# A change to a kernel

A Trainium2 kernel in raw Bass. Each change is traced through the code before it is run; then its result is given, and at the end why.

## The inputs

The reference program's inputs, by name, type and shape:

~~~text
L0_attn_x: float32 [2, 2048, 256]
L0_attn_means: float32 [8, 256]
L0_attn_prompt_weight: float32 [16, 256]
L0_attn_x_proj_weight: float32 [64, 256]
L0_attn_dt_projs_weight: float32 [256, 32]
L0_attn_dt_projs_bias: float32 [256]
L0_attn_A_logs: float32 [256, 16]
L0_attn_Ds: float32 [256]
L0_ffn_w_gate: float32 [256, 8]
L0_ffn_w1: float32 [8, 256, 512]
L0_ffn_w3: float32 [8, 256, 512]
L0_ffn_w2: float32 [8, 512, 256]
~~~

## The kernel

This version passes the check below. Parts that the changes do not touch are left out, as marked.

~~~python
from contextlib import ExitStack
import concourse.bass as bass
from concourse import mybir
F32 = mybir.dt.float32
U32 = mybir.dt.uint32
I32 = mybir.dt.int32
ALU = mybir.AluOpType
ACT = mybir.ActivationFunctionType
AX = mybir.AxisListType.X
P = 128
BATCH, LEN, D = 2, 2048, 256
TOK = BATCH * LEN
NT = TOK // P
KC = D // P
NB = 8
NS, DTR = 16, 32
NX = DTR + 2 * NS
E, H = 8, 512
HC = H // P
ROWW = D + 2
FT = (2 * TOK) // P + E - 1
FTP = FT + 1
CH = 512
NCH = TOK // CH
CPB = LEN // CH
TPC = CH // P
DG = 32
G = D // DG
NH = 4
RING = 4
SPI = 10
TURNS = NCH - 1
EPS_LN, EPS_NORM = 1e-5, 1e-12
BIG = 3.0e38
UNIT_OF_STEP = {0: 0, 1: 1, 2: 2, 3: 3, 5: 4, 6: 5, 7: 6, 8: 7}
ADDS = []
for _s in range(SPI):
    if UNIT_OF_STEP.get(_s) in (3, 4, 5, 6):
        ADDS.append(("scan", UNIT_OF_STEP[_s] - 3))
    ADDS.append(("expert", _s))
APT = len(ADDS)
SETUP_STORES = NCH + 1
def added(turn, kind, n):
    return 16 * (APT * turn + ADDS.index((kind, n)) + 1)
def program(nc, x_in, means_in, prompt_in, xproj_in, dtw_in, dtb_in, alog_in, ds_in, gate_in, w1_in, w3_in, w2_in, out):
    with ExitStack() as ctx:
        def sb(name, shape, dt=F32):
            return ctx.enter_context(nc.sbuf_tensor(name, shape, dt))
        def sem(name):
            return ctx.enter_context(nc.semaphore(name))
        def dram(name, shape):
            return nc.dram_tensor(name, shape, F32, kind="Internal").ap()
        xs_d = dram("xs_d", [TOK, ROWW])
        xe_d = dram("xe_d", [FTP * P, ROWW])
        bc_d = dram("bc_d", [NCH, 2 * NS, CH])
        dd_d = dram("dd_d", [NCH * D, 2 * CH])
        acc_d = dram("acc_d", [TOK + P, D])
        ring = sb("ring", [P, RING, NH, CH])
        bc = sb("bc", [P, 2, 2, NH, CH])
        late = sb("late", [P, 2 * 2 * CH + 2 * TPC * D])
        dd = late[:, 0:2048].rearrange("p (s r c) -> p s r c", s=2, r=2)
        w1 = sb("w1", [P, E * KC * H])
        w3 = sb("w3", [P, E * KC * H])
        w2x = sb("w2x", [P, NT * ROWW])
        w2 = w2x[:, 0:E * HC * D]
        row = w2x[:, :].rearrange("p (t c) -> p t c", c=ROWW)
        row_u = row.bitcast(U32)
        ya = late[:, 2048:3072].rearrange("p (t c) -> p t c", t=TPC)
        yb = late[:, 3072:4096].rearrange("p (t c) -> p t c", t=TPC)
        idb = sb("idb", [P, TPC], U32)
# ... lines 71 to 77 left out
        meta = sb("meta", [P, SPI, 2])
# ... lines 79 to 84 left out
        ye = pool[:, 2560:3072].rearrange("p (s c) -> p s c", s=2)
# ... lines 86 to 91 left out
        over = pool[0:NB, 4616:5128]
# ... lines 93 to 107 left out
        def cut(n, parts=P):
            r = room[0] if room[0][1] + n <= room[0][2] else room[1]
            a = r[1]
            r[1] += n
            assert r[1] <= r[2]
            return r[0][0:parts, a:a + n]
        xnT = cut(2 * KC * CH).rearrange("p (s k c) -> p s k c", s=2, k=KC)
        lg = cut(NT * 16).rearrange("p (t c) -> p t c", c=16)
        pad = cut(ROWW)
        dsb = cut(D)
        ones = cut(2 * NB * NT)
        tri = cut(P)
# ... lines 120 to 168 left out
        def ps(name, cols):
            return ctx.enter_context(nc.psum_tensor(name, [P, cols], F32))
        pb = ps("pb", 1024)
        fa = [ps("fa0", 512), ps("fa1", 512)]
        fb = [ps("fb0", 512), ps("fb1", 512)]
        pt = ps("pt", 512)
        py = ps("py", 512)
        names = """passed x_in0 x_in1 const_in gate_in2 pad_ready pad_put w13_in w2_in ln_stats ln_sd ln_rows ln_tr ln_ev
        ln_mm acc_ready acc_put rows_added pool_const dve_const small_tr small_cp cp_mm cp_ready norm_sq norm_sqrt
        norm_ready sqrt_v sqrt_done chain masks_ready ranks_ready gap_ready exp_gap probs_ready pos_ready
        ffn_pos_ready pool_step xs_put0 xs_put1 xe_put1 xe_put2 aneg_exp
        xs_in pr_tr pr_ut pr_os pr_x pr_xd pr_dp pr_ab pr_ex pr_ln pr_de pr_du bc_put dd_put pr_ids
        bc_in dd_in0 dd_in1 exp_done dbu_done scan_done keep_done h_ready hc_done sum_done y1_done ytr_done
        ya_done yb_done idb_done
        xr_in0 xr_in1 xtr_done xt_done a_done b_done tanh_done s1_done silu_done htr_done ht_done w2_done ye_done
        out_put""".split()
        S = {n: sem(n) for n in names}
        x_sem = [S["x_in0"], S["x_in1"]]
        dd_in = [S["dd_in0"], S["dd_in1"]]
        xr_in = [S["xr_in0"], S["xr_in1"]]
        rows_added = S["rows_added"]
        block = ctx.enter_context(nc.Block())
        def apart(eng):
            eng.sem_inc(S["passed"], 1)
        def unit_index(chunk, g):
            return chunk * G + g
        @block.sync
        def _(sp):
# ... lines 197 to 199 left out
            with sp.Fori(1, NCH // 2) as i:
                for h in range(2):
                    sp.wait_ge(x_sem[h], 16 * i)
                    apart(sp)
                    sp.dma_start(xin[:, bass.ds(8 * i + 4 * h, TPC), :],
                                 x_v[bass.ds(2 * i + h, 1), :, :, :].rearrange("o p j d -> (o p) j d")).then_inc(x_sem[h], 16)
            sp.wait_ge(S["pad_ready"], 3)
            sp.dma_start(xe_d.rearrange("(t p) c -> p t c", p=P),
                         pad.rearrange("p (o c) -> p o c", o=1).to_broadcast([P, FTP, ROWW])).then_inc(S["pad_put"], 16)
            sp.dma_start(acc_d[TOK:TOK + P, :], pad[:, 0:D]).then_inc(S["acc_put"], 16)
            with sp.Fori(0, E) as e:
                for w, src in ((w1, w1_in), (w3, w3_in)):
                    sp.dma_start(w[:, bass.ds(e * (KC * H), KC * H)].rearrange("p (k h) -> p k h", k=KC),
                                 src[bass.ds(e, 1), :, :].rearrange("o (k p) h -> (o p) k h", p=P)).then_inc(S["w13_in"], 16)
            acc_v = acc_d[0:TOK, :].rearrange("(q j p) d -> q p j d", p=P, j=TPC)
            for q in range(NCH):
                sp.wait_ge(S["acc_ready"], q + 1)
                sp.dma_start(acc_v[q], xin[:, TPC * q:TPC * q + TPC, :]).then_inc(S["acc_put"], 16)
            xs_v = xs_d.rearrange("(q j p) c -> q p j c", p=P, j=TPC)
            def load_sorted(c):
                sp.wait_ge(S[f"xs_put{c // CPB}"], 16 * NT // BATCH)
                if c == 0:
                    sp.wait_ge(S["acc_ready"], NCH)
                else:
                    sp.wait_ge(S["pr_tr"], c)
                    sp.wait_ge(S["pr_ids"], c)
                sp.dma_start(xsr, xs_v[c]).then_inc(S["xs_in"], 16)
            def store_dd(c):
                for h in range(KC):
                    sp.wait_ge(S["pr_du"], KC * c + h + 1)
                    sp.dma_start(dd_d[D * c + P * h:D * c + P * h + P, :],
                                 ddst.rearrange("p k c -> p (k c)")).then_inc(S["dd_put"], 16)
            def load_dd(c, g):
                if not (isinstance(c, int) and c == 0 and g < 2):
                    sp.wait_ge(S["exp_done"], unit_index(c, g) - 1)
                    apart(sp)
                    sp.wait_ge(S["dbu_done"], 2 * (unit_index(c, g) - 1))
                apart(sp)
                for q in range(P // DG):
                    sp.dma_start(dd[DG * q:DG * q + DG, g % 2, :, :].rearrange("p k c -> p (k c)"),
                                 dd_d[bass.ds(unit_index(c, g) * DG, DG), :]).then_inc(dd_in[g % 2], 16)
            def load_bc(c, parity):
                for q in range(P // DG):
                    for r in range(2):
                        n = r * NS + NH * q
                        src = bc_d[bass.ds(c, 1), n:n + NH, :].rearrange("o n c -> o (n c)").to_broadcast([DG, NH * CH])
                        sp.dma_start(bc[DG * q:DG * q + DG, parity, r, :, :] if isinstance(parity, int) else
                                     bc[DG * q:DG * q + DG, bass.ds(parity, 1), r, :, :], src).then_inc(S["bc_in"], 16)
# ... lines 248 to 271 left out
            def load_tile(j, parity, slot):
                v = xe_v[bass.ds(j, 1), :, :].rearrange("o p c -> (o p) c")
                sp.dma_start(xr[:, parity, :], v[:, 0:D]).then_inc(xr_in[parity], 16)
                sp.dma_start(meta[:, slot, :], v[:, D:ROWW]).then_inc(xr_in[parity], 16)
# ... lines 276 to 293 left out
                    sp.wait_ge(S["xtr_done"], j)
                    apart(sp)
                    load_tile(j + 1, s % 2, (s + 2) % SPI)
            sp.wait_ge(rows_added, 16 * (APT * TURNS + 1 + TPC))
            sp.dma_start(out.rearrange("b (p r) d -> (b p) (r d)", p=P // BATCH),
                         acc_d[0:TOK, :].rearrange("(p r) d -> p (r d)", p=P)).then_inc(S["out_put"], 16)
            sp.wait_ge(S["bc_in"], 128 * (NCH + 1))
            sp.wait_ge(S["out_put"], 16)
        @block.gpsimd
        def _(po):
            po.memset(ident[:, :], 0.0).then_inc(S["pool_step"], 1)
# ... lines 305 to 309 left out
            for q in range(P // DG):
                po.affine_select(out=fold[:, :], in_=fold[:, :], compare_op=ALU.not_equal, fill=1.0, base=-DG * q,
                                 pattern=[[-1, DG]], channel_multiplier=1).then_inc(S["pool_step"], 1)
                po.wait_ge(S["pool_step"], 4 + q)
            po.affine_select(out=tri, in_=tri, compare_op=ALU.is_gt, fill=0.0, base=0,
                             pattern=[[1, P]], channel_multiplier=-1).then_inc(S["pool_const"], 1)
            po.iota(row_u.bitcast(I32)[:, :, D:D + 1], [[P, NT], [0, 1]], base=0, channel_multiplier=1).then_inc(S["pool_const"], 1)
            po.iota(pad.bitcast(I32)[:, D:D + 1], [[0, 1]], base=TOK, channel_multiplier=1).then_inc(S["pad_ready"], 1)
            po.iota(km8, [[1, NB]], base=-NB, channel_multiplier=0, allow_small_or_imprecise_dtypes=True).then_inc(S["pool_const"], 1)
            po.iota(jt, [[1, FTP]], base=0, channel_multiplier=0, allow_small_or_imprecise_dtypes=True).then_inc(S["pool_const"], 1)
            po.iota(c512, [[CH, NCH]], base=0, channel_multiplier=0, allow_small_or_imprecise_dtypes=True).then_inc(S["pool_const"], 1)
            po.iota(iota512[:, :], [[1, CH]], base=0, channel_multiplier=0, allow_small_or_imprecise_dtypes=True).then_inc(S["pool_const"], 1)
            def scatter(dst, index, t, done):
                po.indirect_dma_start(dst[:, :], bass.IndirectOffsetOnAxis(ap=index[:, t:t + 1], axis=0),
                                      row[:, t, :], None).then_inc(done, 16)
            po.wait_ge(S["pos_ready"], 1)
            po.wait_ge(S["probs_ready"], 1)
            po.wait_ge(S["ln_rows"], NT)
            po.wait_ge(S["pool_const"], 3)
            for t in range(NT):
                scatter(xs_d, pos_a, t, S[f"xs_put{t // (NT // BATCH)}"])
            po.wait_ge(S["ffn_pos_ready"], 1)
            po.wait_ge(S["pad_put"], 16)
            for t in range(NT):
                scatter(xe_d, pos_1, t, S["xe_put1"])
            po.wait_ge(S["xe_put1"], 16 * NT)
            po.wait_ge(S["xs_put0"], 16 * NT // BATCH)
            po.wait_ge(S["xs_put1"], 16 * NT // BATCH)
            po.tensor_copy(row[:, :, D + 1], prob2[:, :]).then_inc(S["pool_const"], 1)
            po.wait_ge(S["pool_const"], 8)
            for t in range(NT):
                scatter(xe_d, pos_2, t, S["xe_put2"])
            def add_rows(index, value, before):
                po.wait_ge(rows_added, before)
                apart(po)
                po.indirect_dma_start(acc_d[:, :], bass.IndirectOffsetOnAxis(ap=index, axis=0), value, None,
                                      compute_op=ALU.add).then_inc(rows_added, 16)
            def add_expert(j, slot, parity, before):
                po.wait_ge(S["ye_done"], j + 1)
                add_rows(meta.bitcast(U32)[:, slot, 0:1], ye[:, parity, :], before)
            def add_scan(c, n, before):
                po.wait_ge(S["yb_done"], c + 1)
                add_rows(idb[:, n:n + 1], yb[:, n, :], before)
            po.wait_ge(S["acc_put"], 16 * SETUP_STORES)
            with po.Fori(0, TURNS) as i:
                for s in range(SPI):
                    k = UNIT_OF_STEP.get(s)
                    if k is not None:
# ... lines 358 to 361 left out
                        r = ring[:, k % RING, :, :].rearrange("p n c -> p (n c)")
                        po.tensor_tensor(r, r, c_rows, ALU.mult).then_inc(S["hc_done"], 1)
                        if k in (3, 4, 5, 6):
                            add_scan(i, k - 3, added(i, "scan", k - 3) - 16)
                    add_expert(SPI * i + s, s, s % 2, added(i, "expert", s) - 16)
            last = 16 * APT * TURNS
            add_expert(FT - 1, (FT - 1) % SPI, (FT - 1) % 2, last)
            for n in range(TPC):
                add_scan(NCH - 1, n, last + 16 * (n + 1))
            po.wait_ge(rows_added, last + 16 * (1 + TPC))
        @block.scalar
        def _(ac):
            n_const = 0
# ... lines 375 to 387 left out
            ac.activation(mrec, msum, ACT.Sqrt).then_inc(S["norm_sqrt"], 1)
            ac.wait_ge(S["small_tr"], 1)
            ac.copy(xprojT[:, :, :].rearrange("p k c -> p (k c)"), pt[:, 0:128]).then_inc(S["small_cp"], 1)
            ac.copy(wg[:, :, 0:NB], pt[:, 128:144].rearrange("p (k r) -> p k r", k=KC)).then_inc(S["small_cp"], 1)
            ac.copy(mT, pt[:, 144:160].rearrange("p (k r) -> p k r", k=KC)).then_inc(S["small_cp"], 1)
            ac.copy(pT, pt[:, 160:192].rearrange("p (k r) -> p k r", k=KC)).then_inc(S["small_cp"], 1)
            ac.copy(dtwT[:, :], pt[0:DTR, 192:448]).then_inc(S["small_cp"], 1)
            ac.wait_ge(S["cp_mm"], 1)
            ac.wait_ge(S["dve_const"], 1)
            ac.copy(cpT[:, DTR + NS:NX], py[0:NB, 0:NS]).then_inc(S["cp_ready"], 1)
            with ac.Fori(0, NCH // 2) as i:
                for h in range(2):
                    q = 2 * i + h
                    ac.wait_ge(S["ln_stats"], q + 1)
                    ac.activation(sd, rt, ACT.Sqrt).then_inc(S["ln_sd"], 1)
                    ac.wait_ge(S["ln_tr"], q + 1)
                    ac.wait_ge(S["ln_mm"], 2 * i)
                    for k, src in enumerate((fa[h], fb[h])):
                        ac.copy(xnT[:, h, k, :], src[:, :]).then_inc(S["ln_ev"], 1)
            ac.wait_ge(S["sqrt_v"], 1)
            ac.activation(rn, var, ACT.Sqrt, scale=float(D)).then_inc(S["sqrt_done"], 1)
# ... lines 409 to 411 left out
            def prepare(c):
                ac.wait_ge(S["pr_tr"], c + 1)
                if c:
                    ac.wait_ge(S["pr_x"], c)
                    ac.wait_ge(S["pr_du"], KC * c)
                for k in range(KC):
                    ac.copy(ut[:, k, :], (fa[0], fb[0])[k][:, :]).then_inc(S["pr_ut"], 1)
                ac.wait_ge(S["pr_x"], c + 1)
                if c:
                    ac.wait_ge(S["bc_put"], 16 * c)
                    ac.wait_ge(S["pr_dp"], KC * c)
                ac.copy(xd[0:NX, :], fa[1][0:NX, :]).then_inc(S["pr_xd"], 1)
                ac.wait_ge(S["pr_xd"], c + 1)
                ac.dma_start(bc_d[c], xd[DTR:NX, :]).then_inc(S["bc_put"], 16)
                for h in range(KC):
                    n = KC * c + h
                    ac.wait_ge(S["pr_dp"], n + 1)
                    if n:
                        ac.wait_ge(S["pr_de"], n)
                    ac.activation(el, (fb[1], pt)[h][:, :], ACT.Abs).then_inc(S["pr_ab"], 1)
                    ac.wait_ge(S["pr_ab"], n + 1)
                    ac.activation(el, el, ACT.Exp, scale=-1.0).then_inc(S["pr_ex"], 1)
                    ac.wait_ge(S["pr_ex"], n + 1)
                    ac.activation(el, el, ACT.Ln, bias=1.0).then_inc(S["pr_ln"], 1)
            def exps(c, g):
                u = unit_index(c, g)
                ac.wait_ge(dd_in[g % 2], 64 * (c * (G // 2) + g // 2 + 1))
                if not (isinstance(c, int) and c == 0 and g < RING):
                    ac.wait_ge(S["sum_done"], u - RING + 1)
                for n in range(NH):
                    ins = ac.activation(ring[:, g % RING, n, :], dd[:, g % 2, 0, :], ACT.Exp,
                                        scale=aneg[:, NH * g + n:NH * g + n + 1])
                ins.then_inc(S["exp_done"], 1)
            def take_y(c, g, last=False):
                u = unit_index(c, g)
                ac.wait_ge(S["ytr_done"], u + 1)
                if not last:
                    ac.wait_ge(S["sum_done"], u + 2)
                if g == 0 and not (isinstance(c, int) and c == 0):
                    ac.wait_ge(S["yb_done"], c)
                ac.copy(ya[:, :, DG * g:DG * g + DG], py[:, 384:512].rearrange("p (j d) -> p j d", j=TPC)).then_inc(S["ya_done"], 1)
            def hand_over(c, before):
                ac.wait_ge(S["ya_done"], G * (c + 1))
                if before is not None:
                    ac.wait_ge(rows_added, before)
                ac.copy(idb[:, :], ids[:, bass.ds(c * TPC, TPC)]).then_inc(S["idb_done"], 1)
                ac.wait_ge(S["idb_done"], c + 1)
                ac.copy(yb[:, :, :].rearrange("p t c -> p (t c)"), ya[:, :, :].rearrange("p t c -> p (t c)")).then_inc(S["yb_done"], 1)
            def take_sum(c, g):
                u = unit_index(c, g)
                ac.wait_ge(S["sum_done"], u + 1)
                if not (isinstance(c, int) and c == 0 and g == 0):
                    ac.wait_ge(S["ytr_done"], u)
                ac.copy(y1[:, :], py[:, 256:384]).then_inc(S["y1_done"], 1)
            prepare(0)
            ac.wait_ge(S["aneg_exp"], 2)
            ac.wait_ge(S["acc_put"], 16 * SETUP_STORES)
            for k in range(G):
                exps(0, k)
                if k >= 3:
# ... lines 472 to 476 left out
            def evac_xt(j, parity):
                ac.wait_ge(S["xtr_done"], j + 1)
                ac.copy(xt[:, parity, :], pt[:, 0:D]).then_inc(S["xt_done"], 1)
            def tanh(j, parity):
                ac.wait_ge(S["a_done"], j + 1)
                ac.activation(sg[:, parity, :], fa[parity][:, :], ACT.Tanh, scale=0.5).then_inc(S["tanh_done"], 1)
            def evac_ht(j):
                ac.wait_ge(S["htr_done"], j + 1)
                ac.wait_ge(S["w2_done"], j)
                ac.copy(ht, pt[:, :]).then_inc(S["ht_done"], 1)
            def evac_y(j, parity, slot, before):
                ac.wait_ge(S["w2_done"], j + 1)
                ac.wait_ge(rows_added, before)
                ac.activation(ye[:, parity, :], py[:, 0:D], ACT.Copy, scale=meta[:, slot, 1:2]).then_inc(S["ye_done"], 1)
            evac_xt(0, 0)
            tanh(0, 0)
            evac_xt(1, 1)
            with ac.Fori(0, TURNS) as i:
                c = i + 1
                for s in range(SPI):
                    j = SPI * i + 1 + s
                    k = UNIT_OF_STEP.get(s)
                    ac.wait_ge(S["htr_done"], j - 1)
                    tanh(j, (s + 1) % 2)
                    evac_ht(j - 1)
                    if k is not None:
# ... lines 503 to 512 left out
                    if k is not None:
                        exps(c, k)
                    if k == 2:
                        hand_over(i, 16 * APT * i)
                    evac_y(j - 1, s % 2, s, added(i, "expert", s - 2) if s >= 2 else 16 * APT * i)
            evac_ht(FT - 1)
            evac_y(FT - 1, (FT - 1) % 2, (FT - 1) % SPI, added(TURNS - 1, "expert", SPI - 2))
            c = NCH - 1
            take_y(c, G - 3)
            take_sum(c, G - 2)
            take_y(c, G - 2)
            take_sum(c, G - 1)
            take_y(c, G - 1, last=True)
            hand_over(c, added(TURNS - 1, "scan", TPC - 1))
        @block.vector
        def _(ve):
            chained = [0]
            def link(ins, base=0):
                chained[0] += 1
                ins.then_inc(S["chain"], 1)
                ve.wait_ge(S["chain"], base + chained[0])
            ve.memset(pad[:, 0:D], 0.0).then_inc(S["pad_ready"], 1)
            ve.memset(pad[:, D + 1:ROWW], 0.0).then_inc(S["pad_ready"], 1)
            ve.memset(ones, 1.0)
            ve.memset(one_row[:, :], 1.0)
            ve.memset(state[:, :], 0.0)
# ... lines 539 to 542 left out
            ve.tensor_tensor_reduce(mjunk, mnat, mnat, 1.0, 0.0, ALU.mult, ALU.add, msum).then_inc(S["norm_sq"], 1)
# ... lines 544 to 548 left out
            LN_LINKS = 16
# ... lines 550 to 563 left out
                    ve.tensor_scalar(rt, mv[:, :, 1], EPS_LN, None, ALU.add).then_inc(S["ln_stats"], 1)
# ... lines 565 to 579 left out
            def over_k(v):
                return v.rearrange("p (t o) -> p t o", o=1).to_broadcast([P, NT, NB])
            def over_t(v):
                return v.rearrange("p (o k) -> p o k", o=1).to_broadcast([P, NT, NB])
            def first_largest(src, top, onehot):
                link(ve.tensor_reduce(top, src, AX, ALU.max))
                link(ve.tensor_tensor(eq, src, over_k(top), ALU.is_equal))
                link(ve.tensor_tensor(eq, eq, over_t(km8), ALU.mult))
                link(ve.tensor_reduce(mn8, eq, AX, ALU.min))
                link(ve.tensor_tensor(onehot, over_t(km8), over_k(mn8), ALU.is_equal))
            ve.wait_ge(S["ln_mm"], NCH)
            ve.wait_ge(S["pool_const"], 7)
            link(ve.tensor_copy(lg.rearrange("p t c -> p (t c)"), py[:, :]))
            first_largest(lg[:, :, NB:2 * NB], m1, o1)
# ... lines 594 to 612 left out
            def tiles_last(v, kind):
                return v[:, 0:half].rearrange("p (b k i) -> p b k i", **by_i) if kind == 0 else \
                    v[:, half:2 * half].rearrange("p (k i) -> p k i", k=NB)
# ... lines 616 to 657 left out
            before_acc = chained[0]
            with ve.Fori(0, NCH) as q:
                x_q = xin[:, bass.ds(TPC * q, TPC), :]
                ve.wait_ge(S["acc_ready"], q)
                link(ve.tensor_tensor(skip, row[:, bass.ds(TPC * q, TPC), 0:D],
                                      dsb.rearrange("p (o d) -> p o d", o=1).to_broadcast([P, TPC, D]), ALU.mult), q)
                ve.tensor_tensor(x_q, x_q, skip, ALU.add).then_inc(S["acc_ready"], 1)
            assert chained[0] - before_acc == 1
            chained[0] = before_acc + NCH
            ve.wait_ge(S["aneg_exp"], 1)
            ve.tensor_scalar(aneg[:, :], aneg[:, :], -1.0, None, ALU.mult).then_inc(S["aneg_exp"], 1)
            def cluster_rows(c):
                if c:
                    ve.wait_ge(S["pr_x"], c)
                link(ve.tensor_scalar(over, iota512[:, :], hi_c[:, c:c + 1], None, ALU.is_ge))
                ve.scalar_tensor_tensor(osort, iota512[:, :], lo_c[:, c:c + 1], over, ALU.is_ge, ALU.subtract).then_inc(S["pr_os"], 1)
            def prepare(c):
                ve.wait_ge(S["xs_in"], 16 * (c + 1))
                ve.tensor_copy(ids[:, TPC * c:TPC * c + TPC], xsr.bitcast(U32)[:, :, D]).then_inc(S["pr_ids"], 1)
                for h in range(KC):
                    n = KC * c + h
                    ve.wait_ge(S["pr_ln"], n + 1)
                    if n:
                        ve.wait_ge(S["dd_put"], 16 * n)
                    ve.scalar_tensor_tensor(ddst[:, 0, :], (fb[1], pt)[h][:, :], 0.0, el, ALU.max, ALU.add).then_inc(S["pr_de"], 1)
                    ve.wait_ge(S["pr_de"], n + 1)
                    ve.wait_ge(S["pr_ut"], KC * (c + 1))
                    ve.tensor_tensor(ddst[:, 1, :], ddst[:, 0, :], ut[:, h, :], ALU.mult).then_inc(S["pr_du"], 1)
            def unit(c, g, parity):
                u = unit_index(c, g)
                ve.wait_ge(dd_in[g % 2], 64 * (c * (G // 2) + g // 2 + 1))
                for half2 in range(2):
                    b_rows = bc[:, parity, 0, 2 * half2:2 * half2 + 2, :] if isinstance(parity, int) else \
                        bc[:, bass.ds(parity, 1), 0, 2 * half2:2 * half2 + 2, :].rearrange("p o n c -> p (o n) c")
                    if not (isinstance(c, int) and c == 0 and g == 0 and half2 == 0):
                        ve.wait_ge(S["scan_done"], 4 * u + 2 * half2)
                    ve.tensor_tensor(pb[:, :].rearrange("p (n c) -> p n c", n=2),
                                     dd[:, g % 2, 1, :].rearrange("p (o c) -> p o c", o=1).to_broadcast([P, 2, CH]),
                                     b_rows, ALU.mult).then_inc(S["dbu_done"], 1)
                    ve.wait_ge(S["dbu_done"], 2 * u + half2 + 1)
                    if half2 == 0:
                        ve.wait_ge(S["exp_done"], u + 1)
                    for m in range(2):
                        n = 2 * half2 + m
                        r = ring[:, g % RING, n, :]
                        ve.tensor_tensor_scan(r, r, pb[:, CH * m:CH * m + CH], state[:, NH * g + n:NH * g + n + 1],
                                              ALU.mult, ALU.add).then_inc(S["scan_done"], 1)
                ve.wait_ge(S["scan_done"], 4 * u + 4)
                ve.tensor_copy(state[:, NH * g:NH * g + NH], ring[:, g % RING, :, CH - 1]).then_inc(S["h_ready"], 1)
# ... lines 707 to 718 left out
            def silu(j, parity):
                ve.wait_ge(S["tanh_done"], j + 1)
                s = sg[:, parity, :]
                ve.scalar_tensor_tensor(s, s, 1.0, fa[parity][:, :], ALU.add, ALU.mult).then_inc(S["s1_done"], 1)
                ve.wait_ge(S["s1_done"], j + 1)
                ve.wait_ge(S["b_done"], j + 1)
                ve.scalar_tensor_tensor(s, s, 0.5, fb[parity][:, :], ALU.mult, ALU.mult).then_inc(S["silu_done"], 1)
# ... lines 726 to 734 left out
                    k = UNIT_OF_STEP.get(s)
                    if k is not None:
                        unit(c, k, (i + 1) % 2)
        @block.tensor
        def _(pe):
            pe.wait_ge(S["const_in"], 16 * 11)
            pe.wait_ge(S["pool_const"], 1)
            pe.wait_ge(S["norm_ready"], 1)
            for k in range(KC):
# ... lines 744 to 748 left out
                ins = pe.transpose(pt[0:DTR, 192 + P * k:192 + P * k + P], dtnat[:, k, :], ident[:, :])
            ins.then_inc(S["small_tr"], 1)
            pe.wait_ge(S["small_cp"], 5)
            for k in range(KC):
                ins = pe.matmul(py[0:NB, 0:NS], mT[:, k, :], pT[:, k, :], start=(k == 0), stop=(k == KC - 1))
            ins.then_inc(S["cp_mm"], 1)
            pe.wait_ge(S["cp_ready"], 1)
            for q in range(NCH):
                h = q % 2
                if q:
                    pe.wait_ge(S["ln_ev"], 4 * (q // 2))
                for t in range(TPC):
                    pe.wait_ge(S["ln_rows"], TPC * q + t + 1)
                    for k, dst in enumerate((fa[h], fb[h])):
                        ins = pe.transpose(dst[:, P * t:P * t + P], row[:, TPC * q + t, P * k:P * k + P], ident[:, :])
# ... lines 764 to 776 left out
            def prepare(c):
                pe.wait_ge(S["xs_in"], 16 * (c + 1))
                pe.wait_ge(S["pr_ut"], KC * c) if c else pe.wait_ge(S["ln_ev"], 2 * NCH)
                for t in range(TPC):
                    for k in range(KC):
                        ins = pe.transpose((fa[0], fb[0])[k][:, P * t:P * t + P], xsr[:, t, P * k:P * k + P], ident[:, :])
                ins.then_inc(S["pr_tr"], 1)
                pe.wait_ge(S["pr_ut"], KC * (c + 1))
                pe.wait_ge(S["pr_os"], c + 1)
                if c:
                    pe.wait_ge(S["pr_xd"], c)
                for k in range(KC):
                    pe.matmul(fa[1][0:NX, :], xprojT[:, k, :], ut[:, k, :], start=(k == 0), stop=False)
                pe.matmul(fa[1][0:NX, :], cpT[:, :], osort, start=False, stop=True).then_inc(S["pr_x"], 1)
                pe.wait_ge(S["pr_xd"], c + 1)
                for h in range(KC):
                    if c:
                        pe.wait_ge(S["pr_de"], KC * (c - 1) + h + 1)
                    dst = (fb[1], pt)[h]
                    pe.matmul(dst[:, :], dtwT[:, P * h:P * h + P], xd[0:DTR, :], start=True, stop=False)
                    pe.matmul(dst[:, :], dtb[:, P * h:P * h + P], one_row[:, :], start=False, stop=True).then_inc(S["pr_dp"], 1)
            def fold_states(c, g):
                u = unit_index(c, g)
                pe.wait_ge(S["hc_done"], u + 1)
                if not (isinstance(c, int) and c == 0 and g == 0):
                    pe.wait_ge(S["y1_done"], u)
                for n in range(NH):
                    for q in range(TPC):
                        ins = pe.matmul(py[DG * q:DG * q + DG, 256:384], fold[:, :], ring[:, g % RING, n, P * q:P * q + P],
                                        start=(n == 0), stop=(n == NH - 1), tile_position=(0, DG * q))
                ins.then_inc(S["sum_done"], 1)
            def turn_y(c, g):
                u = unit_index(c, g)
                pe.wait_ge(S["y1_done"], u + 1)
                if not (isinstance(c, int) and c == 0 and g == 0):
                    pe.wait_ge(S["ya_done"], u)
                pe.transpose(py[:, 384:512], y1[:, :], ident[:, :]).then_inc(S["ytr_done"], 1)
# ... lines 814 to 821 left out
            def turn_x(j, parity, landed):
                pe.wait_ge(xr_in[parity], landed)
                for k in range(KC):
                    ins = pe.transpose(pt[:, P * k:P * k + P], xr[:, parity, P * k:P * k + P], ident[:, :])
                ins.then_inc(S["xtr_done"], 1)
            def up(j, parity):
                apart(pe)
                e = pe.value_load(etab[0:1, bass.ds(j, 1)], min_val=0, max_val=E - 1)
                pe.wait_ge(S["xt_done"], j + 1)
                for w, dst, done in ((w1, fa[parity], S["a_done"]), (w3, fb[parity], S["b_done"])):
                    for k in range(KC):
                        ins = pe.matmul(dst[:, :], xt[:, parity, P * k:P * k + P],
                                        w[:, bass.ds(e * (KC * H) + H * k, H)], start=(k == 0), stop=(k == KC - 1))
                    ins.then_inc(done, 1)
            def turn_h(j, parity):
                pe.wait_ge(S["silu_done"], j + 1)
                for k in range(HC):
                    ins = pe.transpose(pt[:, P * k:P * k + P], sg[:, parity, P * k:P * k + P], ident[:, :])
                ins.then_inc(S["htr_done"], 1)
            def down(j):
                apart(pe)
                e = pe.value_load(etab[0:1, bass.ds(j, 1)], min_val=0, max_val=E - 1)
                pe.wait_ge(S["ht_done"], j + 1)
                for k in range(HC):
                    ins = pe.matmul(py[:, 0:D], ht[:, P * k:P * k + P],
                                    w2[:, bass.ds(e * (HC * D) + D * k, D)], start=(k == 0), stop=(k == HC - 1))
                ins.then_inc(S["w2_done"], 1)
# ... lines 849 to 855 left out
            with pe.Fori(0, TURNS) as i:
                c = i + 1
                for s in range(SPI):
                    j = SPI * i + 1 + s
                    k = UNIT_OF_STEP.get(s)
                    up(j, (s + 1) % 2)
                    turn_h(j - 1, s % 2)
                    pe.wait_ge(S["ye_done"], j - 1)
                    if k is not None:
                        if k >= 3:
                            turn_y(c, k - 3)
# ... lines 867 to 877 left out
                    down(j - 1)
            pe.wait_ge(S["xt_done"], FT + 1)
            turn_h(FT - 1, (FT - 1) % 2)
            pe.wait_ge(S["ye_done"], FT - 1)
            down(FT - 1)
            c = NCH - 1
            pe.wait_ge(S["ye_done"], FT)
            turn_y(c, G - 3)
            fold_states(c, G - 2)
            turn_y(c, G - 2)
            fold_states(c, G - 1)
            turn_y(c, G - 1)
_INS = ["L0_attn_x", "L0_attn_means", "L0_attn_prompt_weight", "L0_attn_x_proj_weight", "L0_attn_dt_projs_weight",
        "L0_attn_dt_projs_bias", "L0_attn_A_logs", "L0_attn_Ds", "L0_ffn_w_gate", "L0_ffn_w1", "L0_ffn_w3", "L0_ffn_w2"]
_OUTS = [((BATCH, LEN, D), "float32")]
def kernel(**inputs):
# ... lines 894 to 899 left out
    for name in _INS:
        a = _np.ascontiguousarray(inputs[name])
        arrays[f"in_{name}_dram"] = a
        args.append(nc.dram_tensor(f"in_{name}_dram", a.shape, _mybir.dt.from_np(a.dtype), kind="ExternalInput").ap())
    for i, (shape, dtype) in enumerate(_OUTS):
        dt = _mybir.dt.from_np(_np.dtype(dtype))
        args.append(nc.dram_tensor(f"out_{i}_dram", shape, dt, kind="ExternalOutput").ap())
# ... lines 907 to 911 left out
~~~

## The check

Each version is built for the chip and then run in the instruction-level simulator with its race detector on. The run must end, and the outputs must be finite and agree with the reference within bounds. A version can fail by a data race, a semaphore race, a deadlock, NaN or inf, wrong values, a read of memory that it has not written, or a refusal by the build. The simulator fills memory that was never written with NaN and refuses most reads of bytes that still belong to an earlier tile. The race detector takes semaphore waits and drains, with what follows from them, as order. Queue order serves between TensorE's matmuls and transposes, except in the row-tile case below; on another engine it does not order a compute instruction's write after an earlier compute instruction's read, whatever the distance. It also counts as data races, when nothing orders them, two engines on one PSUM bank and 32-partition quadrant, reads included; two matmuls from different row tiles of one tiling mode into one bank and quadrant; and two Pool instructions in which different Q7 cores both read or both write the same 16 partitions, the cores being counted from each operand's start partition. A wait on an engine's compute instruction covers its earlier compute instructions. Most reads of SBUF or PSUM bytes last written under another tensor's name are refused, padding included.

## Change 1, to the kernel above

~~~diff
--- before.py
+++ after.py
@@ -33,15 +33,6 @@
 EPS_LN, EPS_NORM = 1e-5, 1e-12
 BIG = 3.0e38
 UNIT_OF_STEP = {0: 0, 1: 1, 2: 2, 3: 3, 5: 4, 6: 5, 7: 6, 8: 7}
-ADDS = []
-for _s in range(SPI):
-    if UNIT_OF_STEP.get(_s) in (3, 4, 5, 6):
-        ADDS.append(("scan", UNIT_OF_STEP[_s] - 3))
-    ADDS.append(("expert", _s))
-APT = len(ADDS)
-SETUP_STORES = NCH + 1
-def added(turn, kind, n):
-    return 16 * (APT * turn + ADDS.index((kind, n)) + 1)
 def program(nc, x_in, means_in, prompt_in, xproj_in, dtw_in, dtb_in, alog_in, ds_in, gate_in, w1_in, w3_in, w2_in, out):
     with ExitStack() as ctx:
         def sb(name, shape, dt=F32):
@@ -54,7 +45,8 @@
         xe_d = dram("xe_d", [FTP * P, ROWW])
         bc_d = dram("bc_d", [NCH, 2 * NS, CH])
         dd_d = dram("dd_d", [NCH * D, 2 * CH])
-        acc_d = dram("acc_d", [TOK + P, D])
+        acc_d = dram("acc_d", [TOK, D])
+        y_d = dram("y_d", [2 * TOK + 2 * P, D])
         ring = sb("ring", [P, RING, NH, CH])
         bc = sb("bc", [P, 2, 2, NH, CH])
         late = sb("late", [P, 2 * 2 * CH + 2 * TPC * D])
@@ -113,7 +105,7 @@
             return r[0][0:parts, a:a + n]
         xnT = cut(2 * KC * CH).rearrange("p (s k c) -> p s k c", s=2, k=KC)
         lg = cut(NT * 16).rearrange("p (t c) -> p t c", c=16)
-        pad = cut(ROWW)
+        pad = cut(2 * ROWW).rearrange("p (s c) -> p s c", s=2)
         dsb = cut(D)
         ones = cut(2 * NB * NT)
         tri = cut(P)
@@ -173,20 +165,20 @@
         fb = [ps("fb0", 512), ps("fb1", 512)]
         pt = ps("pt", 512)
         py = ps("py", 512)
-        names = """passed x_in0 x_in1 const_in gate_in2 pad_ready pad_put w13_in w2_in ln_stats ln_sd ln_rows ln_tr ln_ev
-        ln_mm acc_ready acc_put rows_added pool_const dve_const small_tr small_cp cp_mm cp_ready norm_sq norm_sqrt
+        names = """passed x_in0 x_in1 const_in pad_ready pad_put w13_in w2_in ln_stats ln_sd ln_rows ln_tr ln_ev
+        ln_mm acc_ready acc_put pool_const dve_const small_tr small_cp cp_ready norm_sq norm_sqrt
         norm_ready sqrt_v sqrt_done chain masks_ready ranks_ready gap_ready exp_gap probs_ready pos_ready
         ffn_pos_ready pool_step xs_put0 xs_put1 xe_put1 xe_put2 aneg_exp
         xs_in pr_tr pr_ut pr_os pr_x pr_xd pr_dp pr_ab pr_ex pr_ln pr_de pr_du bc_put dd_put pr_ids
         bc_in dd_in0 dd_in1 exp_done dbu_done scan_done keep_done h_ready hc_done sum_done y1_done ytr_done
         ya_done yb_done idb_done
         xr_in0 xr_in1 xtr_done xt_done a_done b_done tanh_done s1_done silu_done htr_done ht_done w2_done ye_done
-        out_put""".split()
+        out_ready out_put ye_put0 ye_put1 yb_put parts_in0 parts_in1 parts_in2 parts_in3 parts_in4 parts_in5 parts_in6
+        parts_in7""".split()
         S = {n: sem(n) for n in names}
         x_sem = [S["x_in0"], S["x_in1"]]
         dd_in = [S["dd_in0"], S["dd_in1"]]
         xr_in = [S["xr_in0"], S["xr_in1"]]
-        rows_added = S["rows_added"]
         block = ctx.enter_context(nc.Block())
         def apart(eng):
             eng.sem_inc(S["passed"], 1)
@@ -204,22 +196,22 @@
                     sp.dma_start(xin[:, bass.ds(8 * i + 4 * h, TPC), :],
                                  x_v[bass.ds(2 * i + h, 1), :, :, :].rearrange("o p j d -> (o p) j d")).then_inc(x_sem[h], 16)
             sp.wait_ge(S["pad_ready"], 3)
-            sp.dma_start(xe_d.rearrange("(t p) c -> p t c", p=P),
-                         pad.rearrange("p (o c) -> p o c", o=1).to_broadcast([P, FTP, ROWW])).then_inc(S["pad_put"], 16)
-            sp.dma_start(acc_d[TOK:TOK + P, :], pad[:, 0:D]).then_inc(S["acc_put"], 16)
+            for s in range(2):
+                sp.dma_start(xe_d.rearrange("(t s p) c -> s p t c", p=P, s=2)[s],
+                             pad[:, s:s + 1, :].to_broadcast([P, FTP // 2, ROWW])).then_inc(S["pad_put"], 16)
             with sp.Fori(0, E) as e:
                 for w, src in ((w1, w1_in), (w3, w3_in)):
                     sp.dma_start(w[:, bass.ds(e * (KC * H), KC * H)].rearrange("p (k h) -> p k h", k=KC),
                                  src[bass.ds(e, 1), :, :].rearrange("o (k p) h -> (o p) k h", p=P)).then_inc(S["w13_in"], 16)
-            acc_v = acc_d[0:TOK, :].rearrange("(q j p) d -> q p j d", p=P, j=TPC)
+            acc_v = acc_d.rearrange("(q j p) d -> q p j d", p=P, j=TPC)
             for q in range(NCH):
-                sp.wait_ge(S["acc_ready"], q + 1)
+                sp.wait_ge(S["acc_ready"], q + 2)
                 sp.dma_start(acc_v[q], xin[:, TPC * q:TPC * q + TPC, :]).then_inc(S["acc_put"], 16)
             xs_v = xs_d.rearrange("(q j p) c -> q p j c", p=P, j=TPC)
             def load_sorted(c):
                 sp.wait_ge(S[f"xs_put{c // CPB}"], 16 * NT // BATCH)
                 if c == 0:
-                    sp.wait_ge(S["acc_ready"], NCH)
+                    sp.wait_ge(S["acc_ready"], NCH + 1)
                 else:
                     sp.wait_ge(S["pr_tr"], c)
                     sp.wait_ge(S["pr_ids"], c)
@@ -294,11 +286,20 @@
                     sp.wait_ge(S["xtr_done"], j)
                     apart(sp)
                     load_tile(j + 1, s % 2, (s + 2) % SPI)
-            sp.wait_ge(rows_added, 16 * (APT * TURNS + 1 + TPC))
-            sp.dma_start(out.rearrange("b (p r) d -> (b p) (r d)", p=P // BATCH),
-                         acc_d[0:TOK, :].rearrange("(p r) d -> p (r d)", p=P)).then_inc(S["out_put"], 16)
+            sp.wait_ge(S["w2_done"], FT)
+            sp.wait_ge(S["yb_put"], 16 * (TPC * NCH + 1))
+            sp.wait_ge(S["ye_put0"], 16 * ((FT + 1) // 2 + 1))
+            sp.wait_ge(S["ye_put1"], 16 * (FT // 2 + 1))
+            for q in range(NCH):
+                for dst, src in ((w1, acc_d), (w3, y_d[0:TOK, :]), (w2, y_d[TOK:2 * TOK, :])):
+                    sp.dma_start(dst[:, TPC * D * q:TPC * D * q + TPC * D],
+                                 src.rearrange("(p r) d -> p (r d)", p=P)[:, TPC * D * q:TPC * D * q + TPC * D]).then_inc(S[f"parts_in{q}"], 16)
+            for q in range(NCH):
+                sp.wait_ge(S["out_ready"], 2 * q + 2)
+                sp.dma_start(out.rearrange("b (p r) d -> (b p) (r d)", p=P // BATCH)[:, TPC * D * q:TPC * D * q + TPC * D],
+                             w1[:, TPC * D * q:TPC * D * q + TPC * D]).then_inc(S["out_put"], 16)
             sp.wait_ge(S["bc_in"], 128 * (NCH + 1))
-            sp.wait_ge(S["out_put"], 16)
+            sp.wait_ge(S["out_put"], 16 * NCH)
         @block.gpsimd
         def _(po):
             po.memset(ident[:, :], 0.0).then_inc(S["pool_step"], 1)
@@ -314,7 +315,7 @@
             po.affine_select(out=tri, in_=tri, compare_op=ALU.is_gt, fill=0.0, base=0,
                              pattern=[[1, P]], channel_multiplier=-1).then_inc(S["pool_const"], 1)
             po.iota(row_u.bitcast(I32)[:, :, D:D + 1], [[P, NT], [0, 1]], base=0, channel_multiplier=1).then_inc(S["pool_const"], 1)
-            po.iota(pad.bitcast(I32)[:, D:D + 1], [[0, 1]], base=TOK, channel_multiplier=1).then_inc(S["pad_ready"], 1)
+            po.iota(pad.bitcast(I32)[:, :, D:D + 1], [[P, 2], [0, 1]], base=2 * TOK, channel_multiplier=1).then_inc(S["pad_ready"], 1)
             po.iota(km8, [[1, NB]], base=-NB, channel_multiplier=0, allow_small_or_imprecise_dtypes=True).then_inc(S["pool_const"], 1)
             po.iota(jt, [[1, FTP]], base=0, channel_multiplier=0, allow_small_or_imprecise_dtypes=True).then_inc(S["pool_const"], 1)
             po.iota(c512, [[CH, NCH]], base=0, channel_multiplier=0, allow_small_or_imprecise_dtypes=True).then_inc(S["pool_const"], 1)
@@ -322,6 +323,9 @@
             def scatter(dst, index, t, done):
                 po.indirect_dma_start(dst[:, :], bass.IndirectOffsetOnAxis(ap=index[:, t:t + 1], axis=0),
                                       row[:, t, :], None).then_inc(done, 16)
+            po.wait_ge(S["pad_ready"], 3)
+            for at, end, name in ((0, 32, "yb_put"), (32, 80, "ye_put0"), (80, P, "ye_put1")):
+                po.dma_start(y_d[2 * TOK + at:2 * TOK + end, :], pad[at:end, 0, 0:D]).then_inc(S[name], 16)
             po.wait_ge(S["pos_ready"], 1)
             po.wait_ge(S["probs_ready"], 1)
             po.wait_ge(S["ln_rows"], NT)
@@ -329,28 +333,29 @@
             for t in range(NT):
                 scatter(xs_d, pos_a, t, S[f"xs_put{t // (NT // BATCH)}"])
             po.wait_ge(S["ffn_pos_ready"], 1)
-            po.wait_ge(S["pad_put"], 16)
+            po.wait_ge(S["pad_put"], 32)
             for t in range(NT):
                 scatter(xe_d, pos_1, t, S["xe_put1"])
             po.wait_ge(S["xe_put1"], 16 * NT)
             po.wait_ge(S["xs_put0"], 16 * NT // BATCH)
             po.wait_ge(S["xs_put1"], 16 * NT // BATCH)
             po.tensor_copy(row[:, :, D + 1], prob2[:, :]).then_inc(S["pool_const"], 1)
-            po.wait_ge(S["pool_const"], 8)
+            po.iota(row_u.bitcast(I32)[:, :, D:D + 1], [[P, NT], [0, 1]], base=TOK, channel_multiplier=1).then_inc(S["pool_const"], 1)
+            po.wait_ge(S["pool_const"], 9)
             for t in range(NT):
                 scatter(xe_d, pos_2, t, S["xe_put2"])
-            def add_rows(index, value, before):
-                po.wait_ge(rows_added, before)
+            def put_expert(j, slot, parity):
+                po.wait_ge(S["ye_done"], j + 2)
                 apart(po)
-                po.indirect_dma_start(acc_d[:, :], bass.IndirectOffsetOnAxis(ap=index, axis=0), value, None,
-                                      compute_op=ALU.add).then_inc(rows_added, 16)
-            def add_expert(j, slot, parity, before):
-                po.wait_ge(S["ye_done"], j + 1)
-                add_rows(meta.bitcast(U32)[:, slot, 0:1], ye[:, parity, :], before)
-            def add_scan(c, n, before):
+                po.indirect_dma_start(y_d[:, :], bass.IndirectOffsetOnAxis(ap=meta.bitcast(U32)[:, slot, 0:1], axis=0),
+                                      ye[:, parity, :], None).then_inc(S[f"ye_put{parity}"], 16)
+            def add_scan(c, n):
                 po.wait_ge(S["yb_done"], c + 1)
-                add_rows(idb[:, n:n + 1], yb[:, n, :], before)
-            po.wait_ge(S["acc_put"], 16 * SETUP_STORES)
+                apart(po)
+                po.indirect_dma_start(acc_d[:, :], bass.IndirectOffsetOnAxis(ap=idb[:, n:n + 1], axis=0), yb[:, n, :], None,
+                                      compute_op=ALU.add).then_inc(S["yb_put"], 16)
+            po.wait_ge(S["acc_put"], 16 * NCH)
+            po.wait_ge(S["yb_put"], 16)
             with po.Fori(0, TURNS) as i:
                 for s in range(SPI):
                     k = UNIT_OF_STEP.get(s)
@@ -362,13 +367,14 @@
                         r = ring[:, k % RING, :, :].rearrange("p n c -> p (n c)")
                         po.tensor_tensor(r, r, c_rows, ALU.mult).then_inc(S["hc_done"], 1)
                         if k in (3, 4, 5, 6):
-                            add_scan(i, k - 3, added(i, "scan", k - 3) - 16)
-                    add_expert(SPI * i + s, s, s % 2, added(i, "expert", s) - 16)
-            last = 16 * APT * TURNS
-            add_expert(FT - 1, (FT - 1) % SPI, (FT - 1) % 2, last)
+                            add_scan(i, k - 3)
+                    put_expert(SPI * i + s, s, s % 2)
+            put_expert(FT - 1, (FT - 1) % SPI, (FT - 1) % 2)
             for n in range(TPC):
-                add_scan(NCH - 1, n, last + 16 * (n + 1))
-            po.wait_ge(rows_added, last + 16 * (1 + TPC))
+                add_scan(NCH - 1, n)
+            po.wait_ge(S["yb_put"], 16 * (TPC * NCH + 1))
+            po.wait_ge(S["ye_put0"], 16 * ((FT + 1) // 2 + 1))
+            po.wait_ge(S["ye_put1"], 16 * (FT // 2 + 1))
         @block.scalar
         def _(ac):
             n_const = 0
@@ -392,7 +398,7 @@
             ac.copy(mT, pt[:, 144:160].rearrange("p (k r) -> p k r", k=KC)).then_inc(S["small_cp"], 1)
             ac.copy(pT, pt[:, 160:192].rearrange("p (k r) -> p k r", k=KC)).then_inc(S["small_cp"], 1)
             ac.copy(dtwT[:, :], pt[0:DTR, 192:448]).then_inc(S["small_cp"], 1)
-            ac.wait_ge(S["cp_mm"], 1)
+            ac.wait_ge(S["ln_mm"], 1)
             ac.wait_ge(S["dve_const"], 1)
             ac.copy(cpT[:, DTR + NS:NX], py[0:NB, 0:NS]).then_inc(S["cp_ready"], 1)
             with ac.Fori(0, NCH // 2) as i:
@@ -401,7 +407,7 @@
                     ac.wait_ge(S["ln_stats"], q + 1)
                     ac.activation(sd, rt, ACT.Sqrt).then_inc(S["ln_sd"], 1)
                     ac.wait_ge(S["ln_tr"], q + 1)
-                    ac.wait_ge(S["ln_mm"], 2 * i)
+                    ac.wait_ge(S["ln_mm"], 2 * i + 1)
                     for k, src in enumerate((fa[h], fb[h])):
                         ac.copy(xnT[:, h, k, :], src[:, :]).then_inc(S["ln_ev"], 1)
             ac.wait_ge(S["sqrt_v"], 1)
@@ -450,10 +456,9 @@
                 if g == 0 and not (isinstance(c, int) and c == 0):
                     ac.wait_ge(S["yb_done"], c)
                 ac.copy(ya[:, :, DG * g:DG * g + DG], py[:, 384:512].rearrange("p (j d) -> p j d", j=TPC)).then_inc(S["ya_done"], 1)
-            def hand_over(c, before):
+            def hand_over(c):
                 ac.wait_ge(S["ya_done"], G * (c + 1))
-                if before is not None:
-                    ac.wait_ge(rows_added, before)
+                ac.wait_ge(S["yb_put"], 64 * c + 16)
                 ac.copy(idb[:, :], ids[:, bass.ds(c * TPC, TPC)]).then_inc(S["idb_done"], 1)
                 ac.wait_ge(S["idb_done"], c + 1)
                 ac.copy(yb[:, :, :].rearrange("p t c -> p (t c)"), ya[:, :, :].rearrange("p t c -> p (t c)")).then_inc(S["yb_done"], 1)
@@ -465,7 +470,7 @@
                 ac.copy(y1[:, :], py[:, 256:384]).then_inc(S["y1_done"], 1)
             prepare(0)
             ac.wait_ge(S["aneg_exp"], 2)
-            ac.wait_ge(S["acc_put"], 16 * SETUP_STORES)
+            ac.wait_ge(S["acc_put"], 16 * NCH)
             for k in range(G):
                 exps(0, k)
                 if k >= 3:
@@ -482,12 +487,12 @@
                 ac.activation(sg[:, parity, :], fa[parity][:, :], ACT.Tanh, scale=0.5).then_inc(S["tanh_done"], 1)
             def evac_ht(j):
                 ac.wait_ge(S["htr_done"], j + 1)
-                ac.wait_ge(S["w2_done"], j)
                 ac.copy(ht, pt[:, :]).then_inc(S["ht_done"], 1)
             def evac_y(j, parity, slot, before):
                 ac.wait_ge(S["w2_done"], j + 1)
-                ac.wait_ge(rows_added, before)
+                ac.wait_ge(S[f"ye_put{parity}"], before)
                 ac.activation(ye[:, parity, :], py[:, 0:D], ACT.Copy, scale=meta[:, slot, 1:2]).then_inc(S["ye_done"], 1)
+            ac.sem_inc(S["ye_done"], 1)
             evac_xt(0, 0)
             tanh(0, 0)
             evac_xt(1, 1)
@@ -496,7 +501,6 @@
                 for s in range(SPI):
                     j = SPI * i + 1 + s
                     k = UNIT_OF_STEP.get(s)
-                    ac.wait_ge(S["htr_done"], j - 1)
                     tanh(j, (s + 1) % 2)
                     evac_ht(j - 1)
                     if k is not None:
@@ -513,17 +517,17 @@
                     if k is not None:
                         exps(c, k)
                     if k == 2:
-                        hand_over(i, 16 * APT * i)
-                    evac_y(j - 1, s % 2, s, added(i, "expert", s - 2) if s >= 2 else 16 * APT * i)
+                        hand_over(i)
+                    evac_y(j - 1, s % 2, s, 16 * (SPI // 2 * i + s // 2 + 1))
             evac_ht(FT - 1)
-            evac_y(FT - 1, (FT - 1) % 2, (FT - 1) % SPI, added(TURNS - 1, "expert", SPI - 2))
+            evac_y(FT - 1, (FT - 1) % 2, (FT - 1) % SPI, 16 * ((FT - 1) // 2 + 1))
             c = NCH - 1
             take_y(c, G - 3)
             take_sum(c, G - 2)
             take_y(c, G - 2)
             take_sum(c, G - 1)
             take_y(c, G - 1, last=True)
-            hand_over(c, added(TURNS - 1, "scan", TPC - 1))
+            hand_over(c)
         @block.vector
         def _(ve):
             chained = [0]
@@ -531,8 +535,9 @@
                 chained[0] += 1
                 ins.then_inc(S["chain"], 1)
                 ve.wait_ge(S["chain"], base + chained[0])
-            ve.memset(pad[:, 0:D], 0.0).then_inc(S["pad_ready"], 1)
-            ve.memset(pad[:, D + 1:ROWW], 0.0).then_inc(S["pad_ready"], 1)
+            ve.memset(pad[:, :, 0:D], 0.0).then_inc(S["pad_ready"], 1)
+            ve.sem_inc(S["acc_ready"], 1)
+            ve.memset(pad[:, :, D + 1:ROWW], 0.0).then_inc(S["pad_ready"], 1)
             ve.memset(ones, 1.0)
             ve.memset(one_row[:, :], 1.0)
             ve.memset(state[:, :], 0.0)
@@ -587,7 +592,7 @@
                 link(ve.tensor_tensor(eq, eq, over_t(km8), ALU.mult))
                 link(ve.tensor_reduce(mn8, eq, AX, ALU.min))
                 link(ve.tensor_tensor(onehot, over_t(km8), over_k(mn8), ALU.is_equal))
-            ve.wait_ge(S["ln_mm"], NCH)
+            ve.wait_ge(S["ln_mm"], NCH + 1)
             ve.wait_ge(S["pool_const"], 7)
             link(ve.tensor_copy(lg.rearrange("p t c -> p (t c)"), py[:, :]))
             first_largest(lg[:, :, NB:2 * NB], m1, o1)
@@ -658,7 +663,7 @@
             before_acc = chained[0]
             with ve.Fori(0, NCH) as q:
                 x_q = xin[:, bass.ds(TPC * q, TPC), :]
-                ve.wait_ge(S["acc_ready"], q)
+                ve.wait_ge(S["acc_ready"], q + 1)
                 link(ve.tensor_tensor(skip, row[:, bass.ds(TPC * q, TPC), 0:D],
                                       dsb.rearrange("p (o d) -> p o d", o=1).to_broadcast([P, TPC, D]), ALU.mult), q)
                 ve.tensor_tensor(x_q, x_q, skip, ALU.add).then_inc(S["acc_ready"], 1)
@@ -735,6 +740,12 @@
                     k = UNIT_OF_STEP.get(s)
                     if k is not None:
                         unit(c, k, (i + 1) % 2)
+            for q in range(NCH):
+                a, b1, b2 = [w[:, TPC * D * q:TPC * D * q + TPC * D] for w in (w1, w3, w2)]
+                ve.wait_ge(S[f"parts_in{q}"], 48)
+                ve.tensor_tensor(a, a, b1, ALU.add).then_inc(S["out_ready"], 1)
+                ve.wait_ge(S["out_ready"], 2 * q + 1)
+                ve.tensor_tensor(a, a, b2, ALU.add).then_inc(S["out_ready"], 1)
         @block.tensor
         def _(pe):
             pe.wait_ge(S["const_in"], 16 * 11)
@@ -751,11 +762,11 @@
             pe.wait_ge(S["small_cp"], 5)
             for k in range(KC):
                 ins = pe.matmul(py[0:NB, 0:NS], mT[:, k, :], pT[:, k, :], start=(k == 0), stop=(k == KC - 1))
-            ins.then_inc(S["cp_mm"], 1)
+            ins.then_inc(S["ln_mm"], 1)
             pe.wait_ge(S["cp_ready"], 1)
             for q in range(NCH):
                 h = q % 2
-                if q:
+                if q > 1:
                     pe.wait_ge(S["ln_ev"], 4 * (q // 2))
                 for t in range(TPC):
                     pe.wait_ge(S["ln_rows"], TPC * q + t + 1)
@@ -860,7 +871,7 @@
                     k = UNIT_OF_STEP.get(s)
                     up(j, (s + 1) % 2)
                     turn_h(j - 1, s % 2)
-                    pe.wait_ge(S["ye_done"], j - 1)
+                    pe.wait_ge(S["ye_done"], j)
                     if k is not None:
                         if k >= 3:
                             turn_y(c, k - 3)
@@ -878,10 +889,10 @@
                     down(j - 1)
             pe.wait_ge(S["xt_done"], FT + 1)
             turn_h(FT - 1, (FT - 1) % 2)
-            pe.wait_ge(S["ye_done"], FT - 1)
+            pe.wait_ge(S["ye_done"], FT)
             down(FT - 1)
             c = NCH - 1
-            pe.wait_ge(S["ye_done"], FT)
+            pe.wait_ge(S["ye_done"], FT + 1)
             turn_y(c, G - 3)
             fold_states(c, G - 2)
             turn_y(c, G - 2)
~~~

### Trace

1. Hunks in order.
- a. `ADDS`, `APT`, `SETUP_STORES`, `added` removed.
- b. `acc_d` shrinks to [4096, 256]; new `y_d` [8448, 256].
- c. `pad` becomes two rows, 516 floats, from `cut`.
- d. Semaphores: `gate_in2`, `rows_added`, `cp_mm` go; `out_ready`, `ye_put0/1`, `yb_put`, `parts_in0..7` come.
- e. SP: two pad DMAs into `xe_d` (`pad_put` reaches 32); the `acc_d` pad store goes; `acc_ready` waits rise by 1.
- f. SP tail: loads `acc_d` and both halves of `y_d` into `w1`, `w3`, `w2`, then stores `out` from `w1`.
- g. Pool: pad ids from 8192; three priming DMAs into `y_d`; a second `iota` of ids with base 4096; `put_expert` is a plain scatter; `add_scan` has no wait on earlier adds.
- h. ACT: `ln_mm` replaces `cp_mm`; `hand_over` waits on `yb_put`; `evac_y` on `ye_put{parity}`; `sem_inc(ye_done)`; the waits `w2_done >= j` and `htr_done >= j - 1` are dropped.
- i. DVE: pad memsets, `sem_inc(acc_ready)`, final sums.
- j. PE: `ln_mm` increment, `q > 1`, `ye_done` waits rise by 1.

2. Names and space. `gate_in2` has no printed use; lines 197 to 199 and 375 to 387 are left out. There is a net gain of 9 semaphores, about 96 against the 256 on the core, of which some are reserved, that the Trainium skill gives in "Trainium Kernel Development and Optimization". `cut` grows by 258 floats; the bounds of `room` are left out, so the sum cannot be formed.

3. Pad fill. FT = 64 + 7 = 71 and FTP = 72, so `(t s p)` with s = 2 gives t = 36 and the two DMAs write disjoint rows. `pad_ready` still totals 3: two memsets and one iota. Pad ids are 8192 + 128 s + p, at most 8447, inside 8448 rows. Tile j carries pad row s = j % 2, which equals its `ye` parity, so the two parities scatter padding into different rows. `xe_d` scatters wait for `pad_put >= 32`.

4. Priming DMAs. They write `y_d` rows 8192..8223, 8224..8271 and 8272..8319 after `pad_ready >= 3`. Parity 0 scatters later write rows 8192..8319. Are these ordered? Pool waits `yb_put >= 16` before the loop. `evac_y(0)` waits `ye_put0 >= 16`, so the first scatter follows two of the three. The third, on `ye_put1`, gets no wait on its own semaphore from Pool before the loop or from `evac_y(0)`; `evac_y(1)` is the first to wait on `ye_put1`. Tile 0's scatter overlaps rows 8272..8319 only if tile 0 holds padding on partitions 80 and up. That depends on the placement code, which is left out.

5. Shifted counters. `ln_mm` is 1 after the small matmul and q + 2 after chunk q, so `2 * i + 1` and `NCH + 1` are the old waits plus one. `acc_ready` is 1 after the `sem_inc` and q + 2 after chunk q: SP waits 2..9, DVE waits 1..8, `load_sorted(0)` waits 9. `acc_put` totals 8 × 16 = 128 = `16 * NCH`. For q = 1 the removed PE wait was `ln_ev >= 0`, which orders nothing. `ye_done` is j + 2 after `evac_y(j)`: Pool waits j + 2; PE at step j waits j, meaning `evac_y(j - 2)`; the tail waits 71 and 72. The two `sem_inc` precede, on their own engines, every increment that the shifted waits need.

6. `ye_put` counts. The tile in step s of turn i is 10 i + s, and `before` = 16 (5 i + s // 2 + 1). Tile 0 waits 16, the primer. Tile 2 waits 32, primer plus scatter 0. Tile 35 (i = 3, s = 5) waits 16 × 18: primer plus the 17 odd tiles 1..33. Tile 70 waits 16 × 36: primer plus even tiles 0..68. A scatter issues only after its `evac_y`, which follows the previous scatter of that parity, so one DMA is in flight per semaphore. Totals are 16 × 37 and 16 × 36, matching the tail waits.

7. `yb_put`. `hand_over(c)` waits 64 c + 16: 16, 80, up to 464 at c = 7. Adds of chunk c need `yb_done >= c + 1`, so each value equals everything issued so far. The total is 16 × 33. Can accumulating adds collide? Each token occurs once in `xs_d`, so rows are distinct. The four adds of one chunk are nonetheless unordered read-modify-writes declared over `acc_d[:, :]`; they conflict only if the detector takes the whole tensor as footprint. The Trainium skill does not say.

8. Dropped wait in `evac_ht(j)`: `ac.copy(ht, ...)` overwrites what `down(j - 1)` reads. With loop index J, `evac_ht(J - 1)` follows the previous step's `evac_y(J - 2)`, which waited `w2_done >= J - 1`, that is `down(J - 2)` complete. The tail `evac_ht(70)` follows `evac_y(69)` with `w2_done >= 70`. The hazard is closed by that line.

9. Dropped wait before `tanh(J)`: it writes `sg[:, J % 2]`, which `turn_h(J - 2)` reads. `tanh` waits `a_done >= J + 1`, from `up(J)`, issued after `turn_h(J - 2)` on PE, and a wait on an engine's compute instruction covers its earlier compute instructions. `evac_ht(J - 2)` also waited `htr_done >= J - 1`, which follows `silu_done` for DVE's accesses.

10. `meta` slots. `load_tile(j + 1, ...)` overwrites the slot of tile j − 9, which `put_expert(j - 9)` reads as indices. SP waits `xtr_done >= j`. PE in step j − 3 or later had waited `ye_done >= j - 3`, so `evac_y(j - 5)` is complete, and its `ye_put` wait covers scatter j − 7 and j − 9, which share its parity. The place of `turn_x` is in left-out lines.

11. Second `iota`. It writes column 256 of `row` after the waits on `xe_put1`, `xs_put0` and `xs_put1`, so the DMA readers are done. Its neighbour `po.tensor_copy(row[:, :, D + 1], prob2)` writes column 257; both start at partition 0, so the same cores write the same partitions. `pool_const` goes 7 → 9 before the scatters. First choices land in rows 0..4095 and second choices in 4096..8191, each written once before the tail reads.

12. Tail loads. Widths: `w1`, `w3`, `w2` each hold 8192 floats, and `(p r) d` gives 32 × 256 = 8192. `w2_done >= 71` covers `down(70)` and all earlier PE reads of the weights. `yb_put >= 528` follows Pool's `acc_put >= 128`. ACT's scale reads and `meta` are untouched. `parts_in{q}` reaches 48 from three DMAs.

13. Final sums. The operands are SBUF fp32 from partition 0. The second add waits `out_ready >= 2q + 1`, SP waits 2q + 2, and column blocks are disjoint per q. `w2` is read under `w2x`, the name it was written under. The result is acc plus both expert rows, as before.

14. Weighing. No fault is certain on the printed lines; every count closes. Open possibilities are the footprint of the concurrent adds and the `cut` bound. The riskiest new access is the tail overwrite of `w1`, `w3`, `w2`, closed by `sp.wait_ge(S["w2_done"], FT)`. A pass is forecast, with a data race on indirect DMAs the likeliest alternative.

Verdict before the run: it passes the check (chance of passing: 62 in 100).

### Result

The version passed the check.

## Why change 1 passed

A near version failed with a data race:

~~~text
RaceCondition: Single-core race (core 0)
WRITE(y_d) without proper synchronization with prior op WRITE(y_d) that updates ye_put0 to 560, but this WRITE only waited on ye_put0 >= 544. Both are SDMA packets (numbered per (queue, engine) ring, over the whole run, in the order their producers registered them): prior is packet #192 on SWDGE queue 0 (qPoolDynamic) engine 0; current is packet #194 on SWDGE queue 0 (qPoolDynamic) engine 0: same ring (engine 0), but no packet from #192 up to (not including) #194 carries DMB or WB, and a bit on the later packet itself orders nothing before it. Remedy: DMB or WB on the earlier packet (or one be [cut]
[cut]
~~~

From that version to this one (the hunks that bear on the fault; 2 others are left out):

~~~diff
--- before.py
+++ after.py
@@ -47,5 +47,5 @@
         dd_d = dram("dd_d", [NCH * D, 2 * CH])
         acc_d = dram("acc_d", [TOK, D])
-        y_d = dram("y_d", [2 * TOK + P, D])
+        y_d = dram("y_d", [2 * TOK + 2 * P, D])
         ring = sb("ring", [P, RING, NH, CH])
         bc = sb("bc", [P, 2, 2, NH, CH])
@@ -106,5 +106,5 @@
         xnT = cut(2 * KC * CH).rearrange("p (s k c) -> p s k c", s=2, k=KC)
         lg = cut(NT * 16).rearrange("p (t c) -> p t c", c=16)
-        pad = cut(ROWW)
+        pad = cut(2 * ROWW).rearrange("p (s c) -> p s c", s=2)
         dsb = cut(D)
         ones = cut(2 * NB * NT)
@@ -197,6 +197,7 @@
                                  x_v[bass.ds(2 * i + h, 1), :, :, :].rearrange("o p j d -> (o p) j d")).then_inc(x_sem[h], 16)
             sp.wait_ge(S["pad_ready"], 3)
-            sp.dma_start(xe_d.rearrange("(t p) c -> p t c", p=P),
-                         pad.rearrange("p (o c) -> p o c", o=1).to_broadcast([P, FTP, ROWW])).then_inc(S["pad_put"], 16)
+            for s in range(2):
+                sp.dma_start(xe_d.rearrange("(t s p) c -> s p t c", p=P, s=2)[s],
+                             pad[:, s:s + 1, :].to_broadcast([P, FTP // 2, ROWW])).then_inc(S["pad_put"], 16)
             with sp.Fori(0, E) as e:
                 for w, src in ((w1, w1_in), (w3, w3_in)):
@@ -315,5 +316,5 @@
                              pattern=[[1, P]], channel_multiplier=-1).then_inc(S["pool_const"], 1)
             po.iota(row_u.bitcast(I32)[:, :, D:D + 1], [[P, NT], [0, 1]], base=0, channel_multiplier=1).then_inc(S["pool_const"], 1)
-            po.iota(pad.bitcast(I32)[:, D:D + 1], [[0, 1]], base=2 * TOK, channel_multiplier=1).then_inc(S["pad_ready"], 1)
+            po.iota(pad.bitcast(I32)[:, :, D:D + 1], [[P, 2], [0, 1]], base=2 * TOK, channel_multiplier=1).then_inc(S["pad_ready"], 1)
             po.iota(km8, [[1, NB]], base=-NB, channel_multiplier=0, allow_small_or_imprecise_dtypes=True).then_inc(S["pool_const"], 1)
             po.iota(jt, [[1, FTP]], base=0, channel_multiplier=0, allow_small_or_imprecise_dtypes=True).then_inc(S["pool_const"], 1)
@@ -333,5 +334,5 @@
                 scatter(xs_d, pos_a, t, S[f"xs_put{t // (NT // BATCH)}"])
             po.wait_ge(S["ffn_pos_ready"], 1)
-            po.wait_ge(S["pad_put"], 16)
+            po.wait_ge(S["pad_put"], 32)
             for t in range(NT):
                 scatter(xe_d, pos_1, t, S["xe_put1"])
@@ -534,7 +536,7 @@
                 ins.then_inc(S["chain"], 1)
                 ve.wait_ge(S["chain"], base + chained[0])
-            ve.memset(pad[:, 0:D], 0.0).then_inc(S["pad_ready"], 1)
+            ve.memset(pad[:, :, 0:D], 0.0).then_inc(S["pad_ready"], 1)
             ve.sem_inc(S["acc_ready"], 1)
-            ve.memset(pad[:, D + 1:ROWW], 0.0).then_inc(S["pad_ready"], 1)
+            ve.memset(pad[:, :, D + 1:ROWW], 0.0).then_inc(S["pad_ready"], 1)
             ve.memset(ones, 1.0)
             ve.memset(one_row[:, :], 1.0)
~~~

The weak place is the padding that `put_expert` scatters into `y_d`. With `rows_added` gone, scatter j is ordered only after scatter j − 2, through `ac.wait_ge(S[f"ye_put{parity}"], before)` in `evac_y`. Neighbouring tiles can be in flight together. Every padded slot writes the row that its pad id names.

The near version had one pad row, `[[0, 1]], base=2 * TOK`, so both parities wrote rows 8192..8319. Its message names a write that takes `ye_put0` to 560 = 16 × 35, the primer plus 34 even tiles, so tile 66. The racing write waited only for 544, which fits tile 67 alone, since `evac_y(68)` already waits for 560. `evac_y(66)` waited for 16 × 34 = 544, while `evac_y(67)` waits on `ye_put1`.

The rule comes from the Trainium skill, "DMA: Bandwidth & Descriptors": one queue and engine do not order two DMAs, and the ordering a kernel author has is a wait on the first one's semaphore. The message agrees that the shared ring does not order the two writes; the printed part of its remedy names a DMB or WB bit on the earlier packet.

`[[P, 2], [0, 1]], base=2 * TOK` with the `(t s p)` fill gives even tiles rows 8192..8319 and odd tiles rows 8320..8447. Only same-parity scatters then share rows, and the `ye_put` wait orders them. In the kernel before the change all padding shared rows 4096..4223, protected by `po.wait_ge(rows_added, before)`. No printed line reads the pad rows, so harm on a chip is unclear (not run).

The trace in hindsight. Step 3 decided it: pad row s = j % 2 equals the `ye` parity. Step 6 supplied the ordering within a parity. Step 14 ranked the tail overwrite riskiest, but the near version broke at the pad rows.

The result settles the `cut` bound and `gate_in2` of step 2. It also settles step 7: the unordered adds over `acc_d[:, :]` were not reported, so the footprint is likely per row. Step 4's primer on rows 8272..8319 raised no race on these inputs. Steps 2, 4 and 10 rested on left-out lines, and step 7 assumed distinct rows in `xs_d`.

To carry over. When a serial chain of DMA waits is replaced by one semaphore per parity, list every destination row that scatters of different parity can share, dummy padding rows included. Shared rows need the earlier write known complete, for instance by a wait on the earlier DMA's semaphore, because the same queue alone does not order the two writes.
